# Start-up one-hot construction shared between VectorE and ScalarE, with the ScalarE start-up sequence reordered around it

A Trainium2 kernel in raw Bass, reviewed for correctness before it was run.

## The reference

~~~python
import numpy as np
import jax
import jax.numpy as jnp
def _softmax(x, axis=-1):
    return jax.nn.softmax(x, axis=axis)
def _gelu(x):
    return jax.nn.gelu(x, approximate=True)
def _silu(x):
    return jax.nn.silu(x)
def _sigmoid(x):
    return jax.nn.sigmoid(x)
def _layernorm(x, axis=-1, eps=1e-05):
    m = jnp.mean(x, axis=axis, keepdims=True)
    v = jnp.var(x, axis=axis, keepdims=True)
    return (x - m) / jnp.sqrt(v + eps)
def _scatter_add(tgt, idx, src, axis=0):
    return tgt.at[idx].add(src)
def _segment_sum(src, seg, n):
    return jax.ops.segment_sum(src, seg, n)
kernel_name = 'mk_dlrm_tower_d1_rec_r8_55f27a'
def setup_inputs(seed: int=0):
    np.random.seed(seed)
    _w = jnp.asarray
    def _rec_inputs():
        import jax
        import jax.numpy as jnp
        _tk = jax.random.key(seed)
        ids = jnp.stack([jax.random.randint(jax.random.fold_in(_tk, 200 + f), (2048,), 0, v, jnp.int32) for f, v in enumerate([1000, 1000, 12500, 1000, 1250, 125000, 1250, 12500, 1000, 1250, 12500, 1000, 12500, 1000, 1250, 1000, 1250, 12500, 1000, 12500, 1000, 1250, 12500, 1250, 1000, 1000])], axis=1)
        tbl_0 = 0.05 * jax.random.normal(jax.random.fold_in(_tk, 500 + 0), (1000, 128), jnp.float32)
        tbl_1 = 0.05 * jax.random.normal(jax.random.fold_in(_tk, 500 + 1), (1000, 128), jnp.float32)
        tbl_2 = 0.05 * jax.random.normal(jax.random.fold_in(_tk, 500 + 2), (12500, 128), jnp.float32)
        tbl_3 = 0.05 * jax.random.normal(jax.random.fold_in(_tk, 500 + 3), (1000, 128), jnp.float32)
        tbl_4 = 0.05 * jax.random.normal(jax.random.fold_in(_tk, 500 + 4), (1250, 128), jnp.float32)
        tbl_5 = 0.05 * jax.random.normal(jax.random.fold_in(_tk, 500 + 5), (125000, 128), jnp.float32)
        tbl_6 = 0.05 * jax.random.normal(jax.random.fold_in(_tk, 500 + 6), (1250, 128), jnp.float32)
        tbl_7 = 0.05 * jax.random.normal(jax.random.fold_in(_tk, 500 + 7), (12500, 128), jnp.float32)
        tbl_8 = 0.05 * jax.random.normal(jax.random.fold_in(_tk, 500 + 8), (1000, 128), jnp.float32)
        tbl_9 = 0.05 * jax.random.normal(jax.random.fold_in(_tk, 500 + 9), (1250, 128), jnp.float32)
        tbl_10 = 0.05 * jax.random.normal(jax.random.fold_in(_tk, 500 + 10), (12500, 128), jnp.float32)
        tbl_11 = 0.05 * jax.random.normal(jax.random.fold_in(_tk, 500 + 11), (1000, 128), jnp.float32)
        tbl_12 = 0.05 * jax.random.normal(jax.random.fold_in(_tk, 500 + 12), (12500, 128), jnp.float32)
        tbl_13 = 0.05 * jax.random.normal(jax.random.fold_in(_tk, 500 + 13), (1000, 128), jnp.float32)
        tbl_14 = 0.05 * jax.random.normal(jax.random.fold_in(_tk, 500 + 14), (1250, 128), jnp.float32)
        tbl_15 = 0.05 * jax.random.normal(jax.random.fold_in(_tk, 500 + 15), (1000, 128), jnp.float32)
        tbl_16 = 0.05 * jax.random.normal(jax.random.fold_in(_tk, 500 + 16), (1250, 128), jnp.float32)
        tbl_17 = 0.05 * jax.random.normal(jax.random.fold_in(_tk, 500 + 17), (12500, 128), jnp.float32)
        tbl_18 = 0.05 * jax.random.normal(jax.random.fold_in(_tk, 500 + 18), (1000, 128), jnp.float32)
        tbl_19 = 0.05 * jax.random.normal(jax.random.fold_in(_tk, 500 + 19), (12500, 128), jnp.float32)
        tbl_20 = 0.05 * jax.random.normal(jax.random.fold_in(_tk, 500 + 20), (1000, 128), jnp.float32)
        tbl_21 = 0.05 * jax.random.normal(jax.random.fold_in(_tk, 500 + 21), (1250, 128), jnp.float32)
        tbl_22 = 0.05 * jax.random.normal(jax.random.fold_in(_tk, 500 + 22), (12500, 128), jnp.float32)
        tbl_23 = 0.05 * jax.random.normal(jax.random.fold_in(_tk, 500 + 23), (1250, 128), jnp.float32)
        tbl_24 = 0.05 * jax.random.normal(jax.random.fold_in(_tk, 500 + 24), (1000, 128), jnp.float32)
        tbl_25 = 0.05 * jax.random.normal(jax.random.fold_in(_tk, 500 + 25), (1000, 128), jnp.float32)
        _rk = jax.random.fold_in(_tk, 7)
        r_dense_proj = -0.000520686 + 1.00062 * jax.random.normal(jax.random.fold_in(_rk, 101), (2048, 128), jnp.float32)
        W_top1 = 0.0405887 * jax.random.normal(jax.random.fold_in(_tk, 801), (607, 512), jnp.float32)
        W_top2 = 0.0441942 * jax.random.normal(jax.random.fold_in(_tk, 802), (512, 256), jnp.float32)
        W_top3 = 0.0625 * jax.random.normal(jax.random.fold_in(_tk, 803), (256, 1), jnp.float32)
        b_top1 = jnp.zeros((512,), jnp.float32)
        b_top2 = jnp.zeros((256,), jnp.float32)
        return (r_dense_proj, ids, tbl_0, tbl_1, tbl_2, tbl_3, tbl_4, tbl_5, tbl_6, tbl_7, tbl_8, tbl_9, tbl_10, tbl_11, tbl_12, tbl_13, tbl_14, tbl_15, tbl_16, tbl_17, tbl_18, tbl_19, tbl_20, tbl_21, tbl_22, tbl_23, tbl_24, tbl_25, W_top1, b_top1, W_top2, b_top2, W_top3)
    r_dense_proj, ids, tbl_0, tbl_1, tbl_2, tbl_3, tbl_4, tbl_5, tbl_6, tbl_7, tbl_8, tbl_9, tbl_10, tbl_11, tbl_12, tbl_13, tbl_14, tbl_15, tbl_16, tbl_17, tbl_18, tbl_19, tbl_20, tbl_21, tbl_22, tbl_23, tbl_24, tbl_25, W_top1, b_top1, W_top2, b_top2, W_top3 = _rec_inputs()
    def _L0_rec_setup():
        import jax, jax.numpy as jnp
        import numpy as np
        key = jax.random.key(seed)
        k1, k2 = jax.random.split(key)
        B, N_SPARSE, D = (2048, 26, 128)
        dense_proj = jax.random.normal(k1, (B, D), dtype=jnp.float32)
        sparse_embs = jax.random.normal(k2, (B, N_SPARSE, D), dtype=jnp.float32)
        return {'dense_proj': dense_proj, 'sparse_embs': sparse_embs}
    _L0_rec_all = _L0_rec_setup()
    _L0_rec_in = {k: v for k, v in _L0_rec_all.items() if k in ()}
    del _L0_rec_all
    return {'r_dense_proj': r_dense_proj, 'ids': ids, 'tbl_0': tbl_0, 'tbl_1': tbl_1, 'tbl_2': tbl_2, 'tbl_3': tbl_3, 'tbl_4': tbl_4, 'tbl_5': tbl_5, 'tbl_6': tbl_6, 'tbl_7': tbl_7, 'tbl_8': tbl_8, 'tbl_9': tbl_9, 'tbl_10': tbl_10, 'tbl_11': tbl_11, 'tbl_12': tbl_12, 'tbl_13': tbl_13, 'tbl_14': tbl_14, 'tbl_15': tbl_15, 'tbl_16': tbl_16, 'tbl_17': tbl_17, 'tbl_18': tbl_18, 'tbl_19': tbl_19, 'tbl_20': tbl_20, 'tbl_21': tbl_21, 'tbl_22': tbl_22, 'tbl_23': tbl_23, 'tbl_24': tbl_24, 'tbl_25': tbl_25, 'W_top1': W_top1, 'b_top1': b_top1, 'W_top2': W_top2, 'b_top2': b_top2, 'W_top3': W_top3}
def reference(r_dense_proj, ids, tbl_0, tbl_1, tbl_2, tbl_3, tbl_4, tbl_5, tbl_6, tbl_7, tbl_8, tbl_9, tbl_10, tbl_11, tbl_12, tbl_13, tbl_14, tbl_15, tbl_16, tbl_17, tbl_18, tbl_19, tbl_20, tbl_21, tbl_22, tbl_23, tbl_24, tbl_25, W_top1, b_top1, W_top2, b_top2, W_top3):
    import jax
    import jax.numpy as jnp
    def _L0_rec_ref(dense_proj, sparse_embs):
        import jax, jax.numpy as jnp
        import numpy as np
        all_vecs = jnp.concatenate([dense_proj[:, None, :], sparse_embs], axis=1)
        n = all_vecs.shape[1]
        interactions = jnp.einsum('bnd,bmd->bnm', all_vecs, all_vecs)
        rows, cols = np.triu_indices(n, k=1)
        interact_flat = interactions[:, rows, cols]
        return jnp.concatenate([dense_proj, interact_flat], axis=1)
    e = jnp.stack([tbl_0[ids[:, 0]], tbl_1[ids[:, 1]], tbl_2[ids[:, 2]], tbl_3[ids[:, 3]], tbl_4[ids[:, 4]], tbl_5[ids[:, 5]], tbl_6[ids[:, 6]], tbl_7[ids[:, 7]], tbl_8[ids[:, 8]], tbl_9[ids[:, 9]], tbl_10[ids[:, 10]], tbl_11[ids[:, 11]], tbl_12[ids[:, 12]], tbl_13[ids[:, 13]], tbl_14[ids[:, 14]], tbl_15[ids[:, 15]], tbl_16[ids[:, 16]], tbl_17[ids[:, 17]], tbl_18[ids[:, 18]], tbl_19[ids[:, 19]], tbl_20[ids[:, 20]], tbl_21[ids[:, 21]], tbl_22[ids[:, 22]], tbl_23[ids[:, 23]], tbl_24[ids[:, 24]], tbl_25[ids[:, 25]]], axis=1)
    z = _L0_rec_ref(r_dense_proj, e)
    z = z.reshape(z.shape[0], -1)
    h = jnp.concatenate([z, r_dense_proj], axis=1)
    h = jnp.maximum(h @ W_top1 + b_top1, 0.0)
    h = jnp.maximum(h @ W_top2 + b_top2, 0.0)
    y = h @ W_top3
    return y
_drawn_inputs = setup_inputs
def setup_inputs(seed=0):
    import zlib
    import numpy as np
    out = dict(_drawn_inputs(seed))
    spreads = {'b_top1': (0.0, 0.1), 'b_top2': (0.0, 0.1)}
    factors = {}
    for name, (base, spread) in spreads.items():
        noise = np.random.default_rng([zlib.crc32(name.encode()), seed]).standard_normal(out[name].shape)
        drawn = base * np.exp(spread * noise) if base else spread * noise
        out[name] = jnp.asarray(drawn.astype(out[name].dtype))
    for name, factor in factors.items():
        out[name] = (out[name] * factor).astype(out[name].dtype)
    return out
~~~

## The kernel before

This version passed the check below.

~~~python
from contextlib import ExitStack
import numpy as np
import concourse.bass as bass
from concourse import mybir
F32 = mybir.dt.float32
F32R = mybir.dt.float32r
I32 = mybir.dt.int32
ACT = mybir.ActivationFunctionType
ALU = mybir.AluOpType
P = 128
D = 128
TABLES = 26
VECS = TABLES + 1
LOOKUPS = 10
LOOK_ROWS = 1000
LOOK_K = 125
LOOK_CH = LOOK_ROWS // LOOK_K
UNIT_CH = LOOK_CH // 2
LOAD_K = LOOK_K // 16 * 16
RAWS = 4
SLOTS = 5
TURN_UNIT = SLOTS - 1
GATHERS = TABLES - LOOKUPS
ROWS = GATHERS
ROW = 28
HALF = ROW // 2
FOLD = HALF - 1
QUAD = 32
Y_PARTS = P // QUAD
PAIRS = VECS * (VECS - 1) // 2
CHUNKS = 3
CHUNK = PAIRS // CHUNKS
GROUP = 4
GROUPS = GATHERS // GROUP
HALF_GATHERS = GATHERS // 2
HALF_GROUPS = HALF_GATHERS // GROUP
DUOS = LOOKUPS // 2
DUO_BANK = (2, 0, 1, 0, 1)
DUO_BACK = (5, 3, 3, 2, 2)
EARLY = 4
PARTS = 4
GRAM_PARTS = tuple(QUAD * n // PARTS for n in range(PARTS + 1))
H1, H2 = 512, 256
def pair_rows(fields):
    vector = [0] + [1 + f for f in fields]
    rows = []
    for i in range(FOLD):
        for p in range(VECS):
            a, b = (p, i + HALF) if p < i + HALF else (i, p - FOLD)
            a, b = sorted((vector[a], vector[b]))
            rows.append(a * VECS - a * (a + 1) // 2 + b - a - 1)
    return np.array(rows)
def build(nc, dense_rows, ids, look_ids, tables, look_tables, w1_dense, w1_pairs, b1, w2, b2, w3,
          fold_mask, identity, row_numbers, out):
    batch = dense_rows.shape[1]
    tiles = batch // P
    pairs = tiles // 2
    assert tiles % 2 == 0 and pairs >= 3 and len(tables) == GATHERS and GROUPS == 4
    PAIR = 2 * P
    with ExitStack() as ctx:
        def sb(name, shape, dt=F32):
            return ctx.enter_context(nc.sbuf_tensor(name, shape, dt))
        def psum(name, shape):
            return ctx.enter_context(nc.psum_tensor(name, shape, F32))
        def sem(name):
            return ctx.enter_context(nc.semaphore(name))
        ids_sb = sb("ids_sb", [P, tiles, GATHERS], I32)
        vecs = [sb(f"vecs{j}", [P, ROWS, D]) for j in range(2)]
        vecs_both = sb("vecs_T", [D, 2, P, ROW])
        vecs_T = [vecs_both[:, j, :, :] for j in range(2)]
        raw = [sb(f"raw{k}", [P, LOOK_CH * D]) for k in range(RAWS)]
        look_hi = sb("look_hi", [LOOK_K, LOOKUPS, LOOK_CH, D], F32R)
        look_lo = sb("look_lo", [LOOK_K, LOOKUPS, LOOK_CH, D], F32R)
        assert LOOKUPS % 2 == 0 and LOOKUPS % SLOTS == 0
        STEP_IDS = LOOKUPS // 2
        step_ids = [sb(f"step_ids{a}", [P, STEP_IDS, PAIR], I32) for a in range(2)]
        onehot = sb("onehot", [LOOK_K, SLOTS, UNIT_CH, PAIR], F32R)
        looked = sb("looked", [D, LOOKUPS, PAIR])
        row_no = sb("row_no", [P, LOOK_CH])
        gram_rows = sb("gram_rows", [P, 2, FOLD, QUAD])
        pair_rows_sb = sb("pair_rows_sb", [P, PAIRS])
        block_ip = pair_rows_sb[:, :].rearrange("p (i m) -> p i m", i=FOLD)
        dense_new = sb("dense_new", [D, PAIR])
        dense_T = sb("dense_T", [D, PAIR])
        pairs_T = sb("pairs_T", [P, CHUNKS, PAIR])
        h1_T = raw[3][:, 0:H1 // P * PAIR].rearrange("p (c b) -> p c b", c=H1 // P)
        h2_T = raw[0][:, 0:H2 // P * PAIR].rearrange("p (c b) -> p c b", c=H2 // P)
        y_rows = raw[1][:, 0:PAIR // Y_PARTS]
        w1_sb = sb("w1_sb", [P, 1 + CHUNKS, H1])
        w2_sb = sb("w2_sb", [P, H1 // P, H2])
        b2_sb = sb("b2_sb", [P, H2 // P])
        w3_sb = sb("w3_sb", [P, H2 // P, QUAD])
        ident = sb("ident", [P, P])
        mask = sb("mask", [P, FOLD, FOLD], I32)
        look_odd = psum("look_odd", [D, 512])
        vec_act = [psum(f"vec_act{j}", [P, GROUP, P]) for j in range(2)]
        gram = psum("gram", [P, QUAD, QUAD])
        small = psum("small", [P, 512])
        hid1 = psum("hid1", [P, 2, PAIR])
        look_bank = psum("look_ps", [D, 512])
        hid1_bank = hid1[:, :, :].rearrange("p o b -> p (o b)")
        look_ps = [look_bank[:, :], look_odd[:, :], hid1_bank]
        pairs_ps = small[:, 0:CHUNKS * P].rearrange("p (c b) -> p c b", c=CHUNKS)
        hid2 = hid1
        y_ps = small[:, 0:PAIR // Y_PARTS]
        pairs_end = look_bank[:, 0:CHUNKS * P].rearrange("p (c b) -> p c b", c=CHUNKS)
        gram_banks = gram[:, :, :].rearrange("p g n -> p (g n)")
        vec_banks = [bank[:, :, :].rearrange("p v b -> p (v b)") for bank in vec_act]
        hid1_end = [look_bank[:, 0:PAIR], gram_banks[:, 0:PAIR], gram_banks[:, 512:512 + PAIR], vec_banks[0][:, 0:PAIR]]
        hid2_end = [small[:, 0:PAIR], vec_banks[1][:, 0:PAIR]]
        y_ends = [hid1[:, 0, 0:PAIR // Y_PARTS], look_odd[:, 0:PAIR // Y_PARTS]]
        def raw_table(f):
            return raw[f % RAWS][0:LOOK_K, :].rearrange("p (c d) -> p c d", c=LOOK_CH)
        w1_dense_raw = raw[LOOKUPS % RAWS][:, 0:2 * H1].rearrange("p (c n) -> p c n", c=2)
        tile_ids_in, ids_in = sem("tile_ids_in"), sem("ids_in")
        dense_new_in, dense_in = sem("dense_new_in"), sem("dense_in")
        gathered = [[sem(f"gathered{j}_{h}") for h in range(2)] for j in range(2)]
        first_ids_in = sem("first_ids_in")
        step_ids_in = [sem(f"step_ids_in{a}") for a in range(2)]
        table_in = [sem(f"table_in{n}") for n in range(LOOKUPS)]
        table_high, table_split = sem("table_high"), sem("table_split")
        w1_dense_in = sem("w1_dense_in")
        onehot_made, onehot_used, looked_up = sem("onehot_made"), sem("onehot_used"), sem("looked_up")
        early_merged, late_merged = sem("early_merged"), sem("late_merged")
        fold_begun = sem("fold_begun")
        ident_in, weights_in, mask_in, row_no_in = sem("ident_in"), sem("weights_in"), sem("mask_in"), sem("row_no_in")
        dve_set, w1d_summed = sem("dve_set"), sem("w1d_summed")
        turned, copied = sem("turned"), sem("copied")
        dense_placed = sem("dense_placed")
        gram_ready, gram_turned = sem("gram_ready"), sem("gram_turned")
        half_turned, half_copied, folded = sem("half_turned"), sem("half_copied"), sem("folded")
        pairs_ready, pairs_copied = sem("pairs_ready"), sem("pairs_copied")
        h1_ready, h1_copied = sem("h1_ready"), sem("h1_copied")
        h2_ready, h2_copied = sem("h2_ready"), sem("h2_copied")
        y_ready, y_copied, y_out = sem("y_ready"), sem("y_copied"), sem("y_out")
        def at(n):
            return bass.ds(n * P, P)
        def positive(n):
            return not isinstance(n, int) or n > 0
        FIRST_TURN, SECOND_TURN = 6, 4
        def q_bank(j, q):
            return q % 2
        def units(a):
            return [(i, (a * LOOKUPS + i) // 2, (a * LOOKUPS + i) % 2) for i in range(LOOKUPS)]
        with nc.Block() as block:
            @block.sync
            def _(sp):
                def load_dense_new(pair):
                    if positive(pair):
                        sp.wait_ge(dense_placed, 2 * pair)
                    sp.dma_start(dense_new[:, :], dense_rows[:, bass.ds(pair * PAIR, PAIR)]).then_inc(dense_new_in, 16)
                def load_dense(pair):
                    if positive(pair):
                        sp.wait_ge(h1_ready, 2 * pair)
                    sp.dma_start(dense_T[:, :], dense_rows[:, bass.ds(pair * PAIR, PAIR)]).then_inc(dense_in, 16)
                def load_step(s, a, pair, tables=slice(0, STEP_IDS), loaded=None):
                    if positive(s - 1):
                        sp.wait_ge(onehot_made, LOOKUPS * (s - 1))
                    count = (tables.stop - tables.start) * PAIR
                    src = look_ids[a, bass.ds(pair * STEP_IDS * PAIR + tables.start * PAIR, count)]
                    sp.dma_start(step_ids[a][:, tables, :].rearrange("p f b -> p (f b)"),
                                 src.unsqueeze(0).broadcast_to([P, count])).then_inc(loaded or step_ids_in[a], 16)
                def load_table(f):
                    if f >= RAWS:
                        sp.wait_ge(table_split, f - RAWS + 1)
                    src = look_tables[f].rearrange("(p c) d -> p c d", c=LOOK_CH)
                    for rows in (slice(0, LOAD_K), slice(LOAD_K, LOOK_K)):
                        sp.dma_start(raw_table(f)[rows], src[rows]).then_inc(table_in[f], 16)
                def load_weight(dst, src):
                    sp.dma_start(dst, src).then_inc(weights_in, 16)
                sp.dma_start(ids_sb[:, 0, :], ids[:, 0, :]).then_inc(tile_ids_in, 16)
                sp.dma_start(row_no[:, :], row_numbers).then_inc(row_no_in, 16)
                load_step(0, 0, 0, slice(0, 1), first_ids_in)
                sp.dma_start(ids_sb[:, 1:tiles, :], ids[:, 1:tiles, :]).then_inc(ids_in, 16)
                load_table(0)
                load_step(0, 0, 0, slice(1, STEP_IDS))
                load_table(1)
                sp.dma_start(ident[:, :], identity).then_inc(ident_in, 16)
                load_dense_new(0)
                load_table(2)
                load_step(1, 1, 0)
                load_table(3)
                for f in range(4, LOOKUPS):
                    load_table(f)
                load_dense(0)
                load_step(2, 0, 1)
                sp.dma_start(mask[:, :, :].rearrange("p i q -> p (i q)"), fold_mask).then_inc(mask_in, 16)
                load_weight(b2_sb[:, :], b2)
                load_weight(w3_sb[:, :, :].rearrange("p c n -> p (c n)"), w3)
                load_weight(w1_sb[0:CHUNK, 1:3, :], w1_pairs[0:2 * CHUNK, :].rearrange("(c k) n -> k c n", k=CHUNK))
                load_weight(w1_sb[0:CHUNK, 3, :], w1_pairs[2 * CHUNK:3 * CHUNK, :])
                load_weight(w1_sb[CHUNK:CHUNK + 1, 3, :], b1)
                load_weight(w2_sb[:, :, :], w2.rearrange("(c k) n -> k c n", k=P))
                sp.wait_ge(table_split, LOOKUPS - RAWS + 1)
                sp.dma_start(w1_dense_raw, w1_dense.rearrange("(c k) n -> k c n", k=D)).then_inc(w1_dense_in, 16)
                load_step(3, 1, 1)
                load_dense_new(1)
                with sp.Fori(2, pairs) as r:
                    load_step(2 * r, 0, r)
                    load_step(2 * r + 1, 1, r)
                    load_dense(r - 1)
                    load_dense_new(r)
                load_dense(pairs - 1)
                sp.wait_ge(y_out, 16 * (pairs + 1))
            @block.gpsimd
            def _(pool):
                def gather(t):
                    j = t % 2
                    if t >= 2:
                        pool.wait_ge(turned, GROUPS * (t - 1))
                    for k in range(GATHERS):
                        nc.gpsimd.indirect_dma_start(
                            out=vecs[j][:, k, :], out_offset=None, in_=tables[k],
                            in_offset=bass.IndirectOffsetOnAxis(ap=ids_sb[:, t, k:k + 1], axis=0),
                        ).then_inc(gathered[j][k // HALF_GATHERS], 16)
                pool.wait_ge(tile_ids_in, 16)
                gather(0)
                pool.wait_ge(ids_in, 16)
                for t in range(1, tiles):
                    gather(t)
            @block.tensor
            def _(pe):
                def turn_group(t, j, q):
                    n = GROUPS * t + q
                    if positive(n - 1):
                        pe.wait_ge(copied, n - 1)
                    for v in range(GROUP):
                        last = nc.tensor.transpose(vec_act[q_bank(j, q)][:, v, :], vecs[j][:, q * GROUP + v, :],
                                                   ident[:, :])
                    last.then_inc(turned, 1)
                def rows_in(j, pair, half):
                    pe.wait_ge(gathered[j][half], 16 * HALF_GATHERS * (pair + 1))
                def turn_half(t, j, pair, half):
                    rows_in(j, pair, half)
                    for q in range(HALF_GROUPS) if half == 0 else range(HALF_GROUPS, GROUPS):
                        turn_group(t, j, q)
                def look_up(s, a, pair, i):
                    _, f, half = units(a)[i]
                    duo = f // 2
                    bank = look_ps[DUO_BANK[duo]][:, f % 2 * PAIR:(f % 2 + 1) * PAIR]
                    if isinstance(pair, int) and pair == 0 and half == 0:
                        pe.wait_ge(table_split, f + 1)
                    pe.wait_ge(onehot_made, LOOKUPS * s + i + 1)
                    if half == 0 and f % 2 == 0 and positive(DUOS * pair + duo + 1 - DUO_BACK[duo]):
                        pe.wait_ge(looked_up, DUOS * pair + duo + 1 - DUO_BACK[duo])
                    if half == 0 and f == 0 and positive(pair - 2):
                        pe.wait_ge(h2_copied, pair - 1)
                    for c in range(UNIT_CH):
                        ch = half * UNIT_CH + c
                        nc.tensor.matmul(bank, look_hi[:, f, ch, :], onehot[:, i % SLOTS, c, :],
                                         start=ch == 0, stop=False)
                        last = nc.tensor.matmul(bank, look_lo[:, f, ch, :], onehot[:, i % SLOTS, c, :],
                                                start=False, stop=ch == LOOK_CH - 1)
                    last.then_inc(onehot_used, 1)
                def pairs_out(t, j, pair, bank=pairs_ps):
                    pe.wait_ge(folded, t + 1)
                    if positive(t):
                        pe.wait_ge(pairs_copied, t)
                    if j == 0 and positive(pair - 1):
                        pe.wait_ge(y_copied, pair)
                    for c in range(CHUNKS):
                        last = nc.tensor.transpose(
                            bank[0:CHUNK, c, :],
                            pair_rows_sb[:, c * CHUNK:(c + 1) * CHUNK], ident[:, :])
                    last.then_inc(pairs_ready, 1)
                def layer1_operands(o):
                    cols = slice(o * P, (o + 1) * P)
                    operands = [(w1_sb[:, 0, cols], dense_T[:, :])]
                    for c in range(CHUNKS):
                        k = CHUNK + (c == CHUNKS - 1)
                        operands.append((w1_sb[0:k, 1 + c, cols], pairs_T[0:k, c, :]))
                    return operands
                def layer2_operand(o, c):
                    return w2_sb[:, c, o * P:(o + 1) * P], h1_T[:, c, :]
                def layer1(m, half, look=True):
                    if half == 0:
                        pe.wait_ge(pairs_copied, 2 * m + 2)
                        pe.wait_ge(dense_in, 16 * (m + 1))
                        if positive(m):
                            pe.wait_ge(h2_copied, m + 1)
                        if look:
                            pe.wait_ge(looked_up, DUOS * (m + 2) + 1)
                    if half == 1:
                        pe.wait_ge(h1_copied, 2 * m + 1)
                    for o in range(2):
                        for c, operand in enumerate(layer1_operands(2 * half + o)):
                            last = nc.tensor.matmul(hid1[:, o, :], *operand, start=c == 0, stop=c == CHUNKS)
                    last.then_inc(h1_ready, 1)
                def layer2(m, *halves):
                    for o in halves or range(H2 // P):
                        if o == 0:
                            pe.wait_ge(h1_copied, 2 * m + 2)
                        for c in range(H1 // P):
                            last = nc.tensor.matmul(hid2[:, o, :], *layer2_operand(o, c),
                                                    start=c == 0, stop=c == H1 // P - 1)
                        if o == H2 // P - 1:
                            last.then_inc(h2_ready, 1)
                def layer3_parts(bank):
                    for c in range(H2 // P):
                        for g in range(Y_PARTS):
                            last = nc.tensor.matmul(bank[g * QUAD:(g + 1) * QUAD, :], w3_sb[:, c, :],
                                                    h2_T[:, c, g * PAIR // Y_PARTS:(g + 1) * PAIR // Y_PARTS],
                                                    start=c == 0, stop=c == H2 // P - 1)
                    return last
                def layer3(m, bank=y_ps):
                    pe.wait_ge(h2_copied, m + 2)
                    if bank is y_ps:
                        pe.wait_ge(pairs_copied, 2 * m + 3)
                    layer3_parts(bank).then_inc(y_ready, 1)
                def gram_part(j, part):
                    for g in range(GRAM_PARTS[part], GRAM_PARTS[part + 1]):
                        for s in range(P // QUAD):
                            v = vecs_T[j][:, s * QUAD + g, :]
                            last = nc.tensor.matmul(
                                gram[s * QUAD:s * QUAD + VECS, g, 0:2 * FOLD], v[:, 0:VECS],
                                v.rearrange("d (h n) -> d h n", h=2)[:, :, 0:FOLD], start=True, stop=True)
                    return last
                def wait_for_vecs(t, j, pair):
                    pe.wait_ge(copied, GROUPS * (t + 1))
                    pe.wait_ge(dense_placed, t + 1)
                    if j == 0:
                        pe.wait_ge(looked_up, DUOS * (pair + 1))
                        if positive(pair):
                            pe.wait_ge(early_merged, pair)
                    elif positive(pair):
                        pe.wait_ge(late_merged, 2 * pair)
                    if positive(t):
                        pe.wait_ge(gram_turned, t)
                def gram_first(t, j, pair):
                    wait_for_vecs(t, j, pair)
                    gram_part(j, 0)
                    gram_part(j, 1)
                def gram_second(j):
                    gram_part(j, 2)
                    gram_part(j, 3).then_inc(gram_ready, 1)
                def tile(t, j, pair, first=False, mlp=True):
                    n, k, ahead = t + 1, 1 - j, pair + j
                    def unit(i):
                        look_up(t + 2, j, pair + 1, i)
                    if mlp and j == 1:
                        layer1(pair - 1, 1)
                    rows_in(k, ahead, 0)
                    unit(0)
                    turn_group(n, k, 0)
                    unit(1)
                    turn_group(n, k, 1)
                    if not first:
                        pairs_out(t - 1, j, pair)
                    unit(2)
                    unit(3)
                    unit(4)
                    if not mlp:
                        gram_first(t, j, pair)
                    if mlp and j == 1:
                        layer2(pair - 1)
                    unit(5)
                    rows_in(k, ahead, 1)
                    turn_group(n, k, 2)
                    unit(6)
                    turn_group(n, k, 3)
                    unit(7)
                    if mlp and j == 0:
                        layer1(pair - 1, 0)
                    unit(8)
                    if mlp:
                        gram_first(t, j, pair)
                        gram_second(j)
                    if mlp and j == 1:
                        layer3(pair - 1)
                    unit(9)
                    if not mlp:
                        gram_second(j)
                pe.wait_ge(dve_set, 3)
                for i in range(LOOKUPS):
                    if i == FIRST_TURN:
                        pe.wait_ge(ident_in, 16)
                        turn_half(0, 0, 0, 0)
                    look_up(0, 0, 0, i)
                for i in range(LOOKUPS):
                    if i == SECOND_TURN:
                        turn_half(0, 0, 0, 1)
                    look_up(1, 1, 0, i)
                tile(0, 0, 0, first=True, mlp=False)
                tile(1, 1, 0, mlp=False)
                pe.wait_ge(w1d_summed, 1)
                pe.wait_ge(weights_in, 6 * 16)
                with pe.Fori(1, pairs - 1) as r:
                    tile(2 * r, 0, r)
                    tile(2 * r + 1, 1, r)
                last = tiles - 1
                gram_first(last - 1, 0, pairs - 1)
                pairs_out(last - 2, 0, pairs - 1)
                layer1(pairs - 2, 0, look=False)
                gram_second(0)
                turn_half(last, 1, pairs - 1, 0)
                turn_half(last, 1, pairs - 1, 1)
                layer1(pairs - 2, 1)
                gram_first(last, 1, pairs - 1)
                pairs_out(last - 1, 1, pairs - 1, bank=pairs_end)
                layer2(pairs - 2, 0)
                gram_second(1)
                layer2(pairs - 2, 1)
                pe.wait_ge(dense_in, 16 * pairs)
                pe.wait_ge(pairs_copied, last)
                end_ops = [layer1_operands(o) for o in range(H1 // P)]
                for o in (0, 3):
                    nc.tensor.matmul(hid1_end[o], *end_ops[o][0], start=True, stop=False)
                pe.wait_ge(gram_turned, tiles)
                for o in (1, 2):
                    nc.tensor.matmul(hid1_end[o], *end_ops[o][0], start=True, stop=False)
                layer3(pairs - 2, y_ends[0])
                pairs_out(last, 1, pairs)
                pe.wait_ge(pairs_copied, tiles)
                for o in range(H1 // P):
                    for c in range(1, 1 + CHUNKS):
                        end = nc.tensor.matmul(hid1_end[o], *end_ops[o][c], start=False, stop=c == CHUNKS)
                    end.then_inc(h1_ready, 1)
                pe.wait_ge(y_copied, pairs)
                for c, o in ((0, 0), (0, 1), (1, 0), (1, 1), (2, 0), (3, 0), (2, 1), (3, 1)):
                    if o == 0:
                        pe.wait_ge(h1_copied, 2 * (pairs - 1) + c + 1)
                    end = nc.tensor.matmul(hid2_end[o], *layer2_operand(o, c), start=c == 0, stop=c == H1 // P - 1)
                    if c == H1 // P - 1:
                        end.then_inc(h2_ready, 1)
                pe.wait_ge(h2_copied, pairs + 2)
                layer3_parts(y_ends[1]).then_inc(y_ready, 1)
            def copy_group(engine_copy, bank, j, q):
                lo = 1 + q * GROUP
                return engine_copy(vecs_T[j][:, :, lo:lo + GROUP], bank[:, :, :].rearrange("d v b -> d b v"))
            @block.vector
            def _(dve):
                def turn(t):
                    dve.wait_ge(gram_ready, t + 1)
                    nc.vector.transpose(gram_rows[:, :, :, :].rearrange("p h n m -> p (h n m)"),
                                        gram[:, :, 0:2 * FOLD].rearrange("p g n -> p n g")).then_inc(gram_turned, 1)
                    dve.wait_ge(gram_turned, t + 1)
                    if positive(t):
                        dve.wait_ge(pairs_ready, t)
                    nc.vector.tensor_copy(block_ip, gram_rows[:, 1, :, 0:VECS]).then_inc(half_copied, 1)
                    dve.wait_ge(half_copied, t + 1)
                    dve.sem_inc(fold_begun, 1)
                    nc.vector.copy_predicated(block_ip[:, :, HALF:VECS], mask[:, :, :],
                                              gram_rows[:, 0, :, 1:HALF]).then_inc(folded, 1)
                def make_unit(s, a, i, f, half):
                    if positive(LOOKUPS * s + i + 1 - SLOTS):
                        dve.wait_ge(onehot_used, LOOKUPS * s + i + 1 - SLOTS)
                    for c in range(UNIT_CH):
                        ch = half * UNIT_CH + c
                        last = nc.vector.tensor_scalar(
                            onehot[:, i % SLOTS, c, :], step_ids[a][0:LOOK_K, f - a * LOOKUPS // 2, :],
                            row_no[0:LOOK_K, ch:ch + 1], None, ALU.is_equal)
                    last.then_inc(onehot_made, 1)
                def take_low(f):
                    dve.wait_ge(table_high, f + 1)
                    nc.vector.tensor_tensor(look_lo[:, f, :, :], raw_table(f), look_hi[:, f, :, :].bitcast(F32),
                                            ALU.subtract).then_inc(table_split, 1)
                def tile(t, j, pair, first=False, look=True):
                    made = units(j)
                    def unit(i):
                        if look:
                            make_unit(t + 2, j, *made[i])
                    if look:
                        dve.wait_ge(step_ids_in[j], 16 * (pair + 2))
                    for i in range(TURN_UNIT):
                        unit(i)
                    if not first:
                        turn(t - 1)
                    for i in range(TURN_UNIT, LOOKUPS):
                        unit(i)
                nc.vector.memset(gram[:, 0:16, :], 0.0).then_inc(dve_set, 1)
                nc.vector.memset(gram[:, 16:32, :], 0.0).then_inc(dve_set, 1)
                nc.vector.memset(pairs_T[96:P, CHUNKS - 1, :], 1.0).then_inc(dve_set, 1)
                dve.wait_ge(row_no_in, 16)
                dve.wait_ge(first_ids_in, 16)
                for s in range(2):
                    for i, f, half in units(s):
                        if i == 2 * (1 - s):
                            dve.wait_ge(step_ids_in[s], 16)
                        make_unit(s, s, i, f, half)
                        if half == 1:
                            take_low(f)
                tile(0, 0, 0, first=True)
                dve.wait_ge(mask_in, 16)
                tile(1, 1, 0)
                dve.wait_ge(w1_dense_in, 16)
                nc.vector.tensor_tensor(w1_sb[:, 0, :], w1_dense_raw[:, 0, :], w1_dense_raw[:, 1, :],
                                        ALU.add).then_inc(w1d_summed, 1)
                with dve.Fori(1, pairs - 1) as r:
                    tile(2 * r, 0, r)
                    tile(2 * r + 1, 1, r)
                last = tiles - 1
                turn(last - 2)
                dve.wait_ge(folded, last - 1)
                turn(last - 1)
                def turn_half(h):
                    return nc.vector.transpose(gram_rows[:, h, :, :].rearrange("p n m -> p (n m)"),
                                               gram[:, :, h * FOLD:(h + 1) * FOLD].rearrange("p g n -> p n g"))
                dve.wait_ge(gram_ready, tiles)
                dve.wait_ge(folded, last)
                turn_half(1).then_inc(half_turned, 1)
                turn_half(0).then_inc(gram_turned, 1)
                dve.wait_ge(gram_turned, tiles)
                dve.wait_ge(half_copied, tiles)
                dve.sem_inc(fold_begun, 1)
                nc.vector.copy_predicated(block_ip[:, :, HALF:VECS], mask[:, :, :],
                                          gram_rows[:, 0, :, 1:HALF]).then_inc(folded, 1)
            @block.scalar
            def _(act):
                def copy(t, j, q):
                    act.wait_ge(turned, GROUPS * t + q + 1)
                    copy_group(nc.scalar.copy, vec_act[q_bank(j, q)], j, q).then_inc(copied, 1)
                def place_dense(t, j, pair):
                    act.wait_ge(dense_new_in, 16 * (pair + 1))
                    nc.scalar.copy(vecs_T[j][:, :, 0], dense_new[:, j * P:(j + 1) * P]).then_inc(dense_placed, 1)
                def copy_pairs(t, j, bank=pairs_ps):
                    act.wait_ge(pairs_ready, t + 1)
                    nc.scalar.copy(pairs_T[0:CHUNK, :, j * P:(j + 1) * P], bank[0:CHUNK, :, :]).then_inc(pairs_copied, 1)
                def relu1(m, half):
                    act.wait_ge(h1_ready, 2 * m + half + 1)
                    nc.scalar.activation(h1_T[:, 2 * half:2 * half + 2, :], hid1[:, :, :], ACT.Relu).then_inc(h1_copied, 1)
                def relu2(m):
                    act.wait_ge(h2_ready, m + 1)
                    nc.scalar.activation(h2_T[:, 0, :], hid2[:, 0, :], ACT.Relu, bias=b2_sb[:, 0:1])
                    nc.scalar.activation(h2_T[:, 1, :], hid2[:, 1, :], ACT.Relu,
                                         bias=b2_sb[:, 1:2]).then_inc(h2_copied, 1)
                def result(m, bank=y_ps):
                    act.wait_ge(y_ready, m + 1)
                    act.wait_ge(y_out, 16 * (m + 1))
                    nc.scalar.copy(y_rows, bank).then_inc(y_copied, 1)
                    act.wait_ge(y_copied, m + 2)
                    act.dma_start(out[bass.ds(m * Y_PARTS, Y_PARTS), :], y_rows[0:P:QUAD, :]).then_inc(y_out, 16)
                def take_looked(s, a, pair, i):
                    _, f, half = units(a)[i]
                    if half == 0 or f % 2 == 0:
                        return
                    duo, lo = f // 2, f - 1
                    bank = look_ps[DUO_BANK[duo]]
                    tables = bank.rearrange("d (v j b) -> d v j b", v=2, j=2)
                    act.wait_ge(onehot_used, LOOKUPS * s + i + 1)
                    if isinstance(pair, int) and pair == 0:
                        nc.scalar.copy(vecs_both[:, :, :, 1 + ROWS + lo:1 + ROWS + f + 1].rearrange("d j b v -> d v j b"),
                                       tables).then_inc(looked_up, 1)
                    elif f < EARLY:
                        if f == 1 and positive(pair - 1):
                            act.wait_ge(early_merged, pair - 1)
                            act.wait_ge(late_merged, 2 * pair - 3)
                        nc.scalar.copy(looked[:, lo:f + 1, :].rearrange("d v b -> d (v b)"), bank).then_inc(looked_up, 1)
                    else:
                        if f == EARLY + 1 and positive(pair - 1):
                            act.wait_ge(late_merged, 2 * (pair - 1))
                        nc.scalar.copy(vecs_T[0][:, :, 1 + ROWS + lo:1 + ROWS + f + 1].rearrange("d b v -> d v b"),
                                       tables[:, :, 0, :])
                        nc.scalar.copy(looked[:, lo:f + 1, P:PAIR], tables[:, :, 1, :]).then_inc(looked_up, 1)
                def merge(j, pair, early):
                    fs = slice(0, EARLY) if early else slice(EARLY, LOOKUPS)
                    act.wait_ge(looked_up, DUOS * pair + fs.stop // 2)
                    done = early_merged if j == 0 else late_merged
                    nc.scalar.copy(vecs_T[j][:, :, 1 + ROWS + fs.start:1 + ROWS + fs.stop].rearrange("d b v -> d v b"),
                                   looked[:, fs, j * P:(j + 1) * P]).then_inc(done, 1)
                def tile(t, j, pair, first=False, mlp=True, look=True):
                    n, k = t + 1, 1 - j
                    def unit(i):
                        if look:
                            take_looked(t + 2, j, pair + 1, i)
                    if mlp and j == 1:
                        relu1(pair - 1, 1)
                    copy(n, k, 0)
                    copy(n, k, 1)
                    if not first:
                        copy_pairs(t - 1, 1 - j)
                    place_dense(n, k, pair + j)
                    if j == 0 and not first:
                        merge(1, pair, True)
                    if j == 1:
                        merge(0, pair + 1, True)
                    unit(1)
                    unit(3)
                    copy(n, k, 2)
                    unit(5)
                    copy(n, k, 3)
                    if j == 0 and not first:
                        merge(1, pair, False)
                    unit(7)
                    if mlp and j == 0:
                        relu1(pair - 1, 0)
                    if mlp and j == 1:
                        relu2(pair - 1)
                    unit(9)
                    if mlp and j == 1:
                        result(pair - 1)
                def take_high(f):
                    act.wait_ge(table_in[f], 2 * 16)
                    nc.scalar.copy(look_hi[:, f, :, :], raw_table(f)).then_inc(table_high, 1)
                act.sem_inc(y_out, 16)
                act.sem_inc(h2_copied, 1)
                act.sem_inc(y_copied, 1)
                ahead = LOOKUPS // 2
                for k in range(ahead):
                    take_high(k)
                for s in range(2):
                    for i, f, half in units(s):
                        if s == 0 and i == FIRST_TURN:
                            for q in range(HALF_GROUPS):
                                copy(0, 0, q)
                            place_dense(0, 0, 0)
                        if s == 1 and i == SECOND_TURN:
                            for q in range(HALF_GROUPS, GROUPS):
                                copy(0, 0, q)
                        take_looked(s, s, 0, i)
                        if half == 1 and f + ahead < LOOKUPS:
                            take_high(f + ahead)
                tile(0, 0, 0, first=True, mlp=False)
                act.wait_ge(dve_set, 3)
                act.wait_ge(weights_in, 6 * 16)
                tile(1, 1, 0, mlp=False)
                with act.Fori(1, pairs - 1) as r:
                    tile(2 * r, 0, r)
                    tile(2 * r + 1, 1, r)
                last = tiles - 1
                copy_pairs(last - 2, 1)
                merge(1, pairs - 1, True)
                merge(1, pairs - 1, False)
                place_dense(last, 1, pairs - 1)
                relu1(pairs - 2, 0)
                for q in range(GROUPS):
                    copy(last, 1, q)
                relu1(pairs - 2, 1)
                copy_pairs(last - 1, 0, pairs_end)
                relu2(pairs - 2)
                act.wait_ge(half_turned, 1)
                act.wait_ge(pairs_ready, last)
                nc.scalar.copy(block_ip, gram_rows[:, 1, :, 0:VECS]).then_inc(half_copied, 1)
                copy_pairs(last, 1)
                result(pairs - 2, y_ends[0])
                for o in range(H1 // P):
                    act.wait_ge(h1_ready, 2 * (pairs - 1) + o + 1)
                    nc.scalar.activation(h1_T[:, o, :], hid1_end[o], ACT.Relu).then_inc(h1_copied, 1)
                for o in range(H2 // P):
                    act.wait_ge(h2_ready, pairs - 1 + o + 1)
                    nc.scalar.activation(h2_T[:, o, :], hid2_end[o], ACT.Relu, bias=b2_sb[:, o:o + 1]).then_inc(h2_copied, 1)
                result(pairs - 1, y_ends[1])
def kernel(**inputs):
    import concourse.bacc as bacc
    from concourse.bass_utils import run_bass_kernel_spmd
    nc = bacc.Bacc("TRN2", target_bir_lowering=False, num_devices=1)
    w1 = np.asarray(inputs["W_top1"])
    dense = np.ascontiguousarray(np.asarray(inputs["r_dense_proj"]).T)
    ids = np.asarray(inputs["ids"])
    small = [f for f in range(TABLES) if inputs[f"tbl_{f}"].shape[0] == LOOK_ROWS][:LOOKUPS]
    large = [f for f in range(TABLES) if f not in small]
    arrays = {
        "dense": dense,
        "ids": np.ascontiguousarray(ids[:, large].reshape(-1, P, GATHERS).transpose(1, 0, 2)),
        "look_ids": np.ascontiguousarray(ids[:, small].T.reshape(2, LOOKUPS // 2, -1, 2 * P).transpose(0, 2, 1, 3)
                                         .reshape(2, -1)),
        "w1_dense": np.ascontiguousarray(np.concatenate([w1[0:D], w1[D + PAIRS:]], axis=0)),
        "w1_pairs": np.ascontiguousarray(w1[D:D + PAIRS][pair_rows(large + small)]),
        "b1": np.ascontiguousarray(np.asarray(inputs["b_top1"]).reshape(1, H1)),
        "w2": np.ascontiguousarray(inputs["W_top2"]),
        "b2": np.ascontiguousarray(np.asarray(inputs["b_top2"]).reshape(H2 // P, P).T),
        "w3": np.ascontiguousarray(np.pad(np.asarray(inputs["W_top3"]).reshape(H2 // P, P).T[:, :, None],
                                          ((0, 0), (0, 0), (0, QUAD - 1))).reshape(P, -1)),
        "fold_mask": np.ascontiguousarray(np.broadcast_to(
            np.triu(np.ones((FOLD, FOLD), np.int32)).reshape(1, -1), (P, FOLD * FOLD))),
        "identity": np.eye(P, dtype=np.float32),
        "row_numbers": np.arange(P * LOOK_CH, dtype=np.float32).reshape(P, LOOK_CH),
    }
    for f in range(TABLES):
        arrays[f"tbl_{f}"] = np.ascontiguousarray(inputs[f"tbl_{f}"])
    ap = {name: nc.dram_tensor(name, a.shape, mybir.dt.from_np(a.dtype), kind="ExternalInput").ap()
          for name, a in arrays.items()}
    out = nc.dram_tensor("y", (dense.shape[1] * Y_PARTS // (2 * P), 2 * P // Y_PARTS), F32, kind="ExternalOutput").ap()
    build(nc, ap["dense"], ap["ids"], ap["look_ids"], [ap[f"tbl_{f}"] for f in large],
          [ap[f"tbl_{f}"] for f in small], ap["w1_dense"], ap["w1_pairs"], ap["b1"], ap["w2"], ap["b2"],
          ap["w3"], ap["fold_mask"], ap["identity"], ap["row_numbers"], out)
    r = run_bass_kernel_spmd(nc, [arrays], core_ids=[0])
    return np.ascontiguousarray(r.results[0]["y"]).reshape(dense.shape[1], 1)
~~~

## The change

During the first two lookup steps, VectorE builds three of the four one-hot chunks of each unit and ScalarE builds the fourth, which shortens VectorE's start-up path. ScalarE forms `|row - id|` with an Abs activation and then `relu(1 - distance)`, which is exactly 1 on a match and 0 elsewhere for integers. The distance scratch borrows `looked`, which is idle until the next pair. ScalarE's table rounding, group copies and first lookup evacuations are interleaved per table with the new work.

~~~diff
--- before.py
+++ after.py
@@ -120,8 +120,9 @@
         table_in = [sem(f"table_in{n}") for n in range(LOOKUPS)]
         table_high, table_split = sem("table_high"), sem("table_split")
         w1_dense_in = sem("w1_dense_in")
         onehot_made, onehot_used, looked_up = sem("onehot_made"), sem("onehot_used"), sem("looked_up")
+        distance_made, last_made = sem("distance_made"), sem("last_made")
         early_merged, late_merged = sem("early_merged"), sem("late_merged")
         fold_begun = sem("fold_begun")
         ident_in, weights_in, mask_in, row_no_in = sem("ident_in"), sem("weights_in"), sem("mask_in"), sem("row_no_in")
         dve_set, w1d_summed = sem("dve_set"), sem("w1d_summed")
@@ -246,8 +247,10 @@
                     if half == 0 and f == 0 and positive(pair - 2):
                         pe.wait_ge(h2_copied, pair - 1)
                     for c in range(UNIT_CH):
                         ch = half * UNIT_CH + c
+                        if isinstance(pair, int) and pair == 0 and c == UNIT_CH - 1:
+                            pe.wait_ge(last_made, LOOKUPS * s + i + 1)
                         nc.tensor.matmul(bank, look_hi[:, f, ch, :], onehot[:, i % SLOTS, c, :],
                                          start=ch == 0, stop=False)
                         last = nc.tensor.matmul(bank, look_lo[:, f, ch, :], onehot[:, i % SLOTS, c, :],
                                                 start=False, stop=ch == LOOK_CH - 1)
@@ -440,12 +443,12 @@
                     dve.wait_ge(half_copied, t + 1)
                     dve.sem_inc(fold_begun, 1)
                     nc.vector.copy_predicated(block_ip[:, :, HALF:VECS], mask[:, :, :],
                                               gram_rows[:, 0, :, 1:HALF]).then_inc(folded, 1)
-                def make_unit(s, a, i, f, half):
+                def make_unit(s, a, i, f, half, chunks=UNIT_CH):
                     if positive(LOOKUPS * s + i + 1 - SLOTS):
                         dve.wait_ge(onehot_used, LOOKUPS * s + i + 1 - SLOTS)
-                    for c in range(UNIT_CH):
+                    for c in range(chunks):
                         ch = half * UNIT_CH + c
                         last = nc.vector.tensor_scalar(
                             onehot[:, i % SLOTS, c, :], step_ids[a][0:LOOK_K, f - a * LOOKUPS // 2, :],
                             row_no[0:LOOK_K, ch:ch + 1], None, ALU.is_equal)
@@ -475,9 +478,9 @@
                 for s in range(2):
                     for i, f, half in units(s):
                         if i == 2 * (1 - s):
                             dve.wait_ge(step_ids_in[s], 16)
-                        make_unit(s, s, i, f, half)
+                        make_unit(s, s, i, f, half, UNIT_CH - 1)
                         if half == 1:
                             take_low(f)
                 tile(0, 0, 0, first=True)
                 dve.wait_ge(mask_in, 16)
@@ -593,23 +596,44 @@
                     nc.scalar.copy(look_hi[:, f, :, :], raw_table(f)).then_inc(table_high, 1)
                 act.sem_inc(y_out, 16)
                 act.sem_inc(h2_copied, 1)
                 act.sem_inc(y_copied, 1)
-                ahead = LOOKUPS // 2
-                for k in range(ahead):
-                    take_high(k)
-                for s in range(2):
-                    for i, f, half in units(s):
-                        if s == 0 and i == FIRST_TURN:
-                            for q in range(HALF_GROUPS):
-                                copy(0, 0, q)
-                            place_dense(0, 0, 0)
-                        if s == 1 and i == SECOND_TURN:
-                            for q in range(HALF_GROUPS, GROUPS):
-                                copy(0, 0, q)
-                        take_looked(s, s, 0, i)
-                        if half == 1 and f + ahead < LOOKUPS:
-                            take_high(f + ahead)
+                def make_last(n):
+                    f, half = n // 2, n % 2
+                    if n == 2:
+                        act.wait_ge(step_ids_in[0], 16)
+                    if n == LOOKUPS:
+                        act.wait_ge(step_ids_in[1], 16)
+                    if n >= SLOTS:
+                        act.wait_ge(onehot_used, n + 1 - SLOTS)
+                    if n >= 2:
+                        act.wait_ge(last_made, n - 1)
+                    ch = half * UNIT_CH + UNIT_CH - 1
+                    distance = looked[0:LOOK_K, n % 2, :]
+                    nc.scalar.activation(distance, step_ids[f // STEP_IDS][0:LOOK_K, f % STEP_IDS, :], ACT.Abs,
+                                         bias=row_no[0:LOOK_K, ch:ch + 1], scale=-1.0).then_inc(distance_made, 1)
+                    act.wait_ge(distance_made, n + 1)
+                    nc.scalar.activation(onehot[:, n % SLOTS, UNIT_CH - 1, :], distance, ACT.Relu,
+                                         bias=1.0, scale=-1.0).then_inc(last_made, 1)
+                def take_first(duo):
+                    n = 4 * duo + 3
+                    take_looked(n // LOOKUPS, n // LOOKUPS, 0, n % LOOKUPS)
+                act.wait_ge(row_no_in, 16)
+                act.wait_ge(first_ids_in, 16)
+                for f in range(LOOKUPS):
+                    make_last(2 * f)
+                    make_last(2 * f + 1)
+                    take_high(f)
+                    if f == 3:
+                        for q in range(HALF_GROUPS):
+                            copy(0, 0, q)
+                        place_dense(0, 0, 0)
+                    if f == 7:
+                        for q in range(HALF_GROUPS, GROUPS):
+                            copy(0, 0, q)
+                    if f % 2 == 1 and f >= 3:
+                        take_first(f // 2 - 1)
+                take_first(DUOS - 1)
                 tile(0, 0, 0, first=True, mlp=False)
                 act.wait_ge(dve_set, 3)
                 act.wait_ge(weights_in, 6 * 16)
                 tile(1, 1, 0, mlp=False)
~~~

## The check

The check is the build for the chip, then a run in the instruction-level simulator with its race detector on. The run must end, and the outputs must be finite and agree with the reference within bounds. The ways it can end:

A. it passes
B. a data race: two accesses to the same memory (SBUF, PSUM or DRAM) that nothing orders, a PSUM bank conflict among them
C. a semaphore race: a wait that different increments can meet, or an increment or clear that is not ordered with a wait and can change what the wait sees
D. deadlock or hang: instructions wait on each other for ever, whether the build finds the cycle, the simulator stops, or the run times out
E. NaN or inf turns up in an output or on the way
F. wrong values: finite, but they differ from the reference by more than the check allows
G. a read of memory that was never written or still holds another tile's data, or an access out of bounds
H. the build refuses the kernel: no space, an operand or instruction that the hardware rules do not allow, or a check of the builder such as low-precision accumulation
I. the chip stops the program with an error

## The review, before the run

**Slots of `onehot`.** There are twenty start-up units, n = 0..19. `n % SLOTS` equals `i % SLOTS` because 10 is a multiple of 5. VectorE writes chunks 0..2 and ScalarE writes chunk 3. ScalarE reuses a slot after `act.wait_ge(onehot_used, n + 1 - SLOTS)`. TensorE reads chunk 3 after `pe.wait_ge(last_made, LOOKUPS * s + i + 1)`. VectorE resumes writing chunk 3 at unit 20 after `onehot_used >= 16`, and TensorE reached that count only after `last_made >= 16`. These accesses are ordered.

**Scratch in `looked`.** The Relu waits for `distance_made >= n + 1`. Reuse two units later waits for `last_made >= n - 1`, which covers unit n-2. The first later write to `looked[:, 0:2]` follows `onehot_used >= 24`, which is after `last_made >= 20`. Safe.

**Deadlock.**
- `take_high(f)` now follows `make_last(2f+1)`, which needs `onehot_used >= 2f-3`. Those units need only `table_split <= f-1`, so there is no cycle.
- The copies at f=7 need `turned >= 3`, so TensorE must be past unit 13. That needs `last_made >= 14`, `table_split >= 7` and `looked_up >= 2`, all produced by f=6.
- Unit 16 needs `looked_up >= 3`, which comes from `take_first(2)` at f=7 after `onehot_used >= 12`.
- The order and totals of `copied`, `looked_up` and `table_high` are unchanged.

**Numerics and operands.** Ids and rows stay below 1024, so both affine steps are exact. The Trainium skill's ScalarE page gives `func(scale * in + bias)` with a per-partition bias, and it lists Abs and Relu as filler functions in every table set. F32R output from ScalarE is already used for `look_hi`. The int32 input and the constant bias 1.0 are small build risks.

**`step_ids`, the least trusted place.** ScalarE is now a second reader of `step_ids`. The reload in `load_step` still waits only for the VectorE count: `sp.wait_ge(onehot_made, LOOKUPS * (s - 1))`.

- `load_step(2, 0, 1)` overwrites `step_ids[0]`. Before it, `load_table(9)` waits for `table_split >= 6`. That needs `take_low(5)`, hence `take_high(5)`, which ScalarE issues after `make_last(11)` has waited for `distance_made >= 12`. All ScalarE reads for n = 0..9 are therefore finished. This reload is covered, though only by accident.
- `load_step(3, 1, 1)` overwrites `step_ids[1]`. The syncs before it are `table_split >= 7` and `onehot_made >= 20`. VectorE's unit 19 needs `onehot_used >= 15`, and the preceding `take_low(8)` needs `table_high >= 9`. `take_high(8)` follows `make_last(17)`, so ScalarE reads through n=17 are covered.
- `make_last(18)` and `make_last(19)` read `step_ids[1][0:LOOK_K, 4, :]` after `take_high(8)`. `onehot_used >= 15` brings only `last_made >= 15`. `take_low(9)`, the first VectorE step behind `take_high(9)`, comes after the increment to 20.

Nothing therefore orders the Abs reads of units 18 and 19 before the DMA that rewrites all five tables of `step_ids[1]`. The window is real. After `take_high(8)`, VectorE runs `take_low(8)` and six short compares before SP may issue the DMA. ScalarE meanwhile runs four activations with waits between them. A reload that also waited for `distance_made >= LOOKUPS * (s - 1)` in the start-up steps would close it.

**Semaphore ambiguity.** ScalarE's `step_ids_in[0]` and `step_ids_in[1]` waits at 16 precede, through `table_high`, any second load on those semaphores. Each new semaphore has a single incrementing engine. Safe.

Should the simulated timing let the DMA land early, wrong ids would give wrong values, but the race detector would report the unordered pair first.

Chances: A 8, B 82, C 2, D 2, E 1, F 2, G 1, H 2, I 0 (percent).

Forecast: B.

## The result

The version failed with a data race.

~~~text
RaceCondition: Single-core race (core 0)
WRITE(step_ids1) without proper synchronization with prior op READ(step_ids1) which is Activation instruction #56, but this WRITE is only synchronized with Activation instructions through #53. The current op is SDMA packets on HWDGE queue of SP (qSPDynamicHW) engines 0,1,2,3,4,5,6,7,8,9,10,11,12,13,14,15 (#38 on engine 0).
Prior Instruction I-3260 : ACT Activation wait:S[last_made]>=18 out=[dt.float32@looked_set+256:[[2560, 125], [1, 256]]] in=[dt.int32@step_ids1_set+1024:[[1280, 125], [1, 256]], dt.float32@row_no_set+7:[[8, 125], [1, 1]], -1, 0] func=ActivationFunctionType.Abs  update:S[distance_made]++1
Current Instruction I-99 :  SP DMACopy wait:S[onehot_made]>=20 out=[dt.int32@step_ids1_set:[[1280, 128], [1, 1280]]] in=[dt.int32@look_ids_set+11520:[[0, 128], [1, 1280]]] queue=qSPDynamicHW mode=Copy oob_is_err=True cce_op=AluOpType.bypass single_packet=False ant_dge_precooked=True  update:S[step_ids_in1]+=16
~~~

## The repair

A later version passed the same check. Against the failing version:

~~~diff
--- before.py
+++ after.py
@@ -157,6 +157,8 @@
                 def load_step(s, a, pair, tables=slice(0, STEP_IDS), loaded=None):
                     if positive(s - 1):
                         sp.wait_ge(onehot_made, LOOKUPS * (s - 1))
+                    if isinstance(s, int) and s in (2, 3):
+                        sp.wait_ge(last_made, LOOKUPS * (s - 1))
                     count = (tables.stop - tables.start) * PAIR
                     src = look_ids[a, bass.ds(pair * STEP_IDS * PAIR + tables.start * PAIR, count)]
                     sp.dma_start(step_ids[a][:, tables, :].rearrange("p f b -> p (f b)"),
~~~

## Why

**The fault.** The change makes ScalarE a second reader of `step_ids`. In `make_last`, the Abs activation takes `step_ids[f // STEP_IDS][0:LOOK_K, f % STEP_IDS, :]` as its input. The reload in `load_step` was left as it was: `sp.wait_ge(onehot_made, LOOKUPS * (s - 1))`. `onehot_made` is incremented only by VectorE, in `make_unit`, so it counts VectorE's reads and says nothing directly about ScalarE's.

In the version before the change VectorE was the only reader, and the count was sufficient.

**Which instructions.**
- The write is `load_step(3, 1, 1)`: its wait is `onehot_made >= 20`, which is `LOOKUPS * (3 - 1)`.
- The read has input offset 1024 = 4 × 256, so `f % STEP_IDS` is 4 and f is 9.
- `row_no` is read at column 7, so half is 1.
- The output is at `looked` + 256, so n is odd, and the wait is `last_made >= 18`, which is n - 1. All of these give `make_last(19)`.

**Why the tool says #53.** Count ScalarE's copies and activations from the start.
- Each f issues four activations and one `take_high`, so f = 0..8 gives 45.
- At f = 3 there are two group copies and one `place_dense`; at f = 7 there are two more group copies.
- `take_first` adds one copy each at f = 3, 5 and 7.

The sum is 45 + 3 + 2 + 3 = 53, and number 53 is `take_high(8)`. Then `make_last(18)` is #54 and #55, and the Abs of `make_last(19)` is #56. This agrees with the message.

**Why ordering stops there.** Before unit 19, VectorE has run `take_low(8)`, which waits for `table_high >= 9` and so for `take_high(8)`. Unit 19 also waits for `onehot_used >= 15`, and TensorE's unit 14 brings only `last_made >= 15`. The next link, `take_low(9)` behind `take_high(9)`, comes after the increment of `onehot_made` to 20. By the same chain #54, the Abs of unit 18, is uncovered too. The tool names only #56.

**The repair.** The added lines are:
- `if isinstance(s, int) and s in (2, 3):`
- `sp.wait_ge(last_made, LOOKUPS * (s - 1))`

For s = 3 the wait is for 20. Each increment of `last_made` comes from a Relu issued after `act.wait_ge(distance_made, n + 1)`. Twenty increments therefore mean that all twenty Abs reads have completed. This is a cure: the reload now waits for the reader it had ignored.

For s = 2 the wait is for 10. By code order those reads were already covered. `load_table(9)` waits for `table_split >= 6`; that needs `take_high(5)`, which follows `make_last(11)`. The extra wait makes this explicit. No run separates the two waits, so the evidence does not show whether s = 3 alone would pass.

Later reloads inside `sp.Fori(2, pairs)` need nothing more. They follow the wait for 20 in SP's program order, and ScalarE does not read `step_ids` after the start-up loop.

**Not settled.** The message shows a missing order. It does not show that any value came out wrong.

## On a chip

Yes, it could: the Trainium skill's architecture page says that engines run in parallel and are ordered only by semaphores, so the DMA could replace pair 0's ids with pair 1's while the Abs of unit 18 or 19 still has to read them. Chunk 3 of that one-hot would then be built from the wrong ids, and some of the first pair's looked-up rows for table slot 9 could be wrong with no error. This rests on that page and the code; no chip run is shown, and whether the timing would allow it is not known.

## The review in hindsight

The review was right in letter, buffer and instructions. The deciding step was to notice that `step_ids` had gained a reader and then to follow the reload's wait back to the last ScalarE instruction it covers: "`take_high(8)` follows `make_last(17)`, so ScalarE reads through n=17 are covered." The tool's "only synchronized with Activation instructions through #53" is that same boundary, since #53 counts out to `take_high(8)`.

It also separated the `step_ids[0]` reload, covered through the table loads, from the `step_ids[1]` reload, which was not.

One flaw: "The window is real" is backed by instruction counts and no durations. It was not needed for the forecast, because the race report rests on missing order. The review's own remedy, waiting on `distance_made`, differs from the repair's `last_made` and was not run.

## What to carry to other kernels

When part of a loop's work moves to a second engine, list every buffer the moved code reads as well as those it writes, and find each place that later overwrites those inputs. A wait on the first engine's progress count does not by itself cover the second engine's reads. Indirect chains through other semaphores may cover all but the last iterations, so check the final trips by number. Make the overwriting DMA also wait on a count that the new reader's completion raises, keeping its wait for the old reader.
